# A change to a kernel

A Trainium2 kernel in raw Bass. Each change is traced through the code before it is run; then its result is given, and at the end why.

## The inputs

The reference program's inputs, by name, type and shape:

~~~text
x: float32 [1250, 768]
src: int32 [20000]
dst: int32 [20000]
L0_gnn_W1: float32 [768, 768]
L0_gnn_a_src1: float32 [8, 96]
L0_gnn_a_dst1: float32 [8, 96]
L0_gnn_b1: float32 [768]
L0_gnn_W2: float32 [768, 768]
L0_gnn_a_src2: float32 [1, 768]
L0_gnn_a_dst2: float32 [1, 768]
L0_gnn_b2: float32 [768]
L0_ffn_Wg: float32 [768, 4]
L0_ffn_bg: float32 [4]
L0_ffn_We: float32 [4, 768, 8]
L0_ffn_be: float32 [4, 8]
L0_ffn_W1: float32 [4, 8, 768, 384]
L0_ffn_b1: float32 [4, 8, 384]
L0_ffn_W2: float32 [4, 8, 384, 768]
L0_ffn_b2: float32 [4, 8, 768]
~~~

## The kernel

This version passes the check below. Parts that the changes do not touch are left out, as marked.

~~~python
import concourse.bass as bass
from concourse import mybir
from contextlib import ExitStack
F32 = mybir.dt.float32
F32R = mybir.dt.float32r
BF16 = mybir.dt.bfloat16
I32 = mybir.dt.int32
I16 = mybir.dt.int16
U16 = mybir.dt.uint16
ALU = mybir.AluOpType
ACT = mybir.ActivationFunctionType
AX = mybir.AxisListType
P = 128
N = 1250
NT = -(-N // P)
NP = NT * P
TAIL = N - (NT - 1) * P
D = 768
KD = D // P
HALF = D // 2
EDGES = 20000
EP = -(-EDGES // (2 * P))
# ... lines 23 to 29 left out
TW = D + E
# ... lines 31 to 48 left out
SLOPE = 0.2
LN_EPS = 1e-5
NOT_A_NEIGHBOUR = -1e30
PARTS = ((0, 512), (512, 512), (1024, 256))
# ... lines 53 to 57 left out
def node_features(nc, s, x, w1, edge_src, edge_dst, att1):
    with ExitStack() as ctx:
        def sb(name, shape, dt=F32):
            return ctx.enter_context(nc.sbuf_tensor(name, shape, dt))
        def sem(name):
            return semaphore(nc, s, name)
# ... lines 64 to 88 left out
        span = sb("span", [P, 2, 2 * NT])
# ... lines 90 to 103 left out
        pe_al, al_kept, pe_alc, stored = sem("pe_al"), sem("al_kept"), sem("pe_alc"), sem("stored")
        split_hi = sem("split_hi")
        id_done, stat_done = sem("id_done"), sem("stat_done")
        with nc.Block() as block:
# ... lines 108 to 138 left out
            def _(dve):
                step = [0]
                def then(ins):
                    step[0] += 1
                    ins.then_inc(dve_step, 1)
                    dve.wait_ge(dve_step, step[0])
# ... lines 145 to 224 left out
            def _(act):
# ... lines 226 to 235 left out
                with act.Fori(0, NT // 2) as i:
                    for u in range(2):
                        t = 2 * i + u
                        act.wait_ge(pe_xt, t + 1)
                        nc.scalar.activation(
                            s.x_t[:, bass.ds(t, 1), :, :].rearrange("p o (b k) n -> p (o b) (k n)", b=2),
                            ps_x[:, u, :, 0:HALF], ACT.Copy).then_inc(xt_kept, 1)
                for c, (at, width) in enumerate(PARTS):
                    act.wait_ge(pe_al, c + 1)
                    nc.scalar.activation(al_rows[:, at:at + width], ps_al[0:16, c, 0:width],
                                         ACT.Copy).then_inc(al_kept, 1)
            @block.tensor
            def _(pe):
# ... lines 249 to 260 left out
                nc.tensor.transpose(ps_m[0:1, 0:2 * NT], span_col[:, :],
                                    s.ident[0:2 * NT, 0:2 * NT]).then_inc(pe_edges, 1)
# ... lines 263 to 295 left out
                pe.wait_ge(al_kept, 3)
# ... lines 297 to 300 left out
def transform_and_count(nc, s):
    with ExitStack() as ctx:
        def sb(name, shape, dt=F32):
            return ctx.enter_context(nc.sbuf_tensor(name, shape, dt))
        def sem(name):
            return semaphore(nc, s, name)
# ... lines 307 to 317 left out
        best = sb("best", [P, 2, H1])
        ps_h = ctx.enter_context(nc.psum_tensor("ps_h", [P, 2, 512], F32))
        ps_c = ctx.enter_context(nc.psum_tensor("ps_c", [P, 3, 512], F32))
# ... lines 321 to 323 left out
        onehot_made, onehot_used, rel_made = sem("onehot_made"), sem("onehot_used"), sem("rel_made")
        counted, counts_kept, turned, turned_kept = sem("counted"), sem("counts_kept"), sem("turned"), sem("turned_kept")
        mask_made, maxed, best_kept = sem("mask_made"), sem("maxed"), sem("best_kept")
        mask_out = [sem("mask_out0"), sem("mask_out1")]
        with nc.Block() as block:
            @block.sync
            def _(sp):
                sp.dma_start(al_src[:, :, :].rearrange("p h n -> p (h n)"),
                             s.al_dram.ap()[0:H1, :].rearrange("(o h) n -> o (h n)", o=1)
                             .broadcast_to([P, H1 * NP])).then_inc(al_in, 16)
# ... lines 334 to 342 left out
            def _(pool):
                nc.gpsimd.memset(s.h_ext[:, :, :, C1:C1 + 1], 1.0).then_inc(ones_set, 1)
                with pool.Fori(0, NT // 2) as i:
                    for u in range(2):
                        t = 2 * i + u
                        pool.wait_ge(xhi_made, t + 1)
                        nc.gpsimd.tensor_tensor(
                            xt_lo[:, u, :], s.x_t[:, bass.ds(t, 1), :, :].rearrange("p o k n -> p (o k n)"),
                            xt_hi[:, u, :].bitcast(F32), ALU.subtract).then_inc(xlo_made, 1)
            @block.scalar
            def _(act):
# ... lines 354 to 356 left out
                with act.Fori(0, NT // 2) as i:
                    for u in range(2):
                        t = 2 * i + u
                        act.wait_ge(h_kept, t + 2)
                        nc.scalar.activation(
                            xt_hi[:, u, :], s.x_t[:, bass.ds(t, 1), :, :].rearrange("p o k n -> p (o k n)"),
                            ACT.Copy).then_inc(xhi_made, 1)
# ... lines 364 to 368 left out
                        nc.scalar.activation(counts[:, 1024:NP], ps_c[:, 2, 0:256], ACT.Copy).then_inc(counts_kept, 1)
# ... lines 370 to 380 left out
                        nc.scalar.activation(
                            s.count[:, 8:NT, bass.ds(t * P, P)],
                            ps_t[:, 2, 0:2 * P].rearrange("p (b n) -> p b n", n=P),
                            ACT.Copy).then_inc(turned_kept, 1)
            @block.vector
            def _(dve):
                nc.vector.memset(zeros[:, :], 0.0).then_inc(zeroed, 1)
                dve.sem_inc(mask_made, 1)
                made = dve.alloc_register("made_dve")
# ... lines 390 to 392 left out
                def one_hots(t, u):
                    nc.vector.tensor_scalar(dst_rel[:, u, :], s.dst_f[:, :], s.block_col[:, bass.ds(t, 1)],
                                            None, ALU.subtract).then_inc(rel_made, 1)
                    dve.wait_ge(rel_made, t + 1)
                    first = dve.value_load(s.ranges[0:1, bass.ds(t, 1)], min_val=0, max_val=EP - 1)
                    end = dve.value_load(s.ranges[0:1, bass.ds(t + NT, 1)], min_val=1, max_val=EP)
# ... lines 399 to 409 left out
                def largest(t, i, u, first=False):
                    dve.wait_ge(counts_kept, t + 2)
                    if not first:
                        dve.wait_ge(mask_out[u], 16 * i)
                    nc.vector.tensor_scalar(mask[:, u, :], counts[:, :], 0.0, NOT_A_NEIGHBOUR,
                                            ALU.is_equal, ALU.mult).then_inc(mask_made, 1)
                    dve.wait_ge(al_in, 16)
                    dve.wait_ge(mask_made, t + 2)
                    for h in range(H1):
                        if h >= 2:
                            dve.reg_add(freed, freed, 1)
                            now = dve.snap(freed)
                            dve.wait_ge(al_in, 16)
                            dve.wait_ge(maxed, now)
                        nc.vector.tensor_tensor_reduce(
                            junk[:, h % 2, :], mask[:, u, :], al_src[:, h, :], 1.0,
                            2.0 * NOT_A_NEIGHBOUR, ALU.add, ALU.max, best[:, u, h:h + 1]).then_inc(maxed, 1)
                    dve.reg_add(freed, freed, 2)
                    dve.wait_ge(maxed, (t + 1) * H1)
                    nc.vector.tensor_copy(s.al_max[:, bass.ds(t, 1), :].rearrange("p o h -> p (o h)"),
                                          best[:, u, :]).then_inc(best_kept, 1)
                    dve.wait_ge(best_kept, t + 1)
# ... lines 432 to 445 left out
            def _(pe):
                pe.sem_inc(onehot_used, HOTS)
                pe.wait_ge(zeroed, 1)
                made = pe.alloc_register("made_pe")
                pe.reg_mov(made, 0)
                with pe.Fori(0, NT // 2) as i:
                    for u in range(2):
                        t = 2 * i + u
                        first = pe.value_load(s.ranges[0:1, bass.ds(t, 1)], min_val=0, max_val=EP - 1)
                        end = pe.value_load(s.ranges[0:1, bass.ds(t + NT, 1)], min_val=1, max_val=EP)
# ... lines 456 to 490 left out
def attend_by_head(nc, s, bias1, w2, w2_t, att2):
    with ExitStack() as ctx:
        def sb(name, shape, dt=F32):
            return ctx.enter_context(nc.sbuf_tensor(name, shape, dt))
        def sem(name):
            return ctx.enter_context(nc.semaphore(name))
        RINGX = 4
        HIGH_AL = 2 * 32 + 2
        WIDE_AL = HIGH_AL + 32
        rel = sb("rel", [P, NT, 2, H1])
        top = sb("top", [P, 2, NT, H1])
        bend = sb("bend", [P, NT, H1])
# ... lines 503 to 506 left out
        steep, flat = (row_0[:, 0, :], row_1[:, 0, :]), (row_0[:, 1, :], row_1[:, 1, :])
        late = -(-2 * NP // D)
        score = sb("score", [P, RINGX, NP])
# ... lines 510 to 524 left out
        cols_made, rel_made, rel_turned, rel_kept, rel_out = (sem("cols_made"), sem("rel_made_2"), sem("rel_turned"),
                                                              sem("rel_kept"), sem("rel_out"))
        rows_in = [sem("rows_in0"), sem("rows_in1")]
        head_set, scored, exped, joined, mixed = (sem("head_set"), sem("scored"), sem("exped"), sem("joined"),
# ... lines 529 to 545 left out
        with nc.Block() as block:
            @block.sync
            def _(sp):
# ... lines 549 to 551 left out
                sp.wait_ge(rel_kept, 3)
                sp.dma_start(s.rel_dram.ap(), rel_rows[:, :]).then_inc(rel_out, 16)
                sp.wait_ge(rel_out, 16)
                def load_rows(h, u):
                    sp.dma_start(steep[u], s.rel_dram.ap()[h:h + 1, :].broadcast_to([P, NP])) \
                      .then_inc(rows_in[u], 16)
                    sp.dma_start(flat[u], s.rel_dram.ap()[h + H1:h + H1 + 1, :].broadcast_to([P, NP])) \
                      .then_inc(rows_in[u], 16)
                stored = [0]
                def store_g(h, u):
                    sp.wait_ge(elued, h + 3)
                    now = g_head[:, u, :].rearrange("p (t n) -> p t n", n=P)
                    for k in range(h * C1 // P, (h * C1 + C1 - 1) // P + 1):
                        a, b = max(h * C1, k * P), min(h * C1 + C1, k * P + P)
                        for first, end in (((0, 2), (2, NT)) if h == H1 - 1 else ((0, NT),)):
                            sp.dma_start(s.g[a - k * P:b - k * P, first:end, k, :],
                                         now[a - h * C1:b - h * C1, first:end, :]).then_inc(g_out, 16)
# ... lines 569 to 588 left out
                sp.dma_start(s.count_dram.ap(), s.count[:, :, :]).then_inc(count_out, 16)
                w2_rows = w2.rearrange("(k p) d -> p k d", p=P)
                sp.dma_start(w2_raw[:, late:KD, :], w2_rows[:, late:KD, :]).then_inc(w2_in, 16)
                for h in range(H1):
                    if h < H1 - 2:
                        sp.wait_ge(scored, (h + 1) * NT)
                        load_rows(h + 2, h % 2)
                    elif h == H1 - 2:
                        sp.wait_ge(scored, (H1 - 1) * NT)
# ... lines 598 to 607 left out
            def _(pool):
# ... lines 609 to 611 left out
                def stage_terms(h, u):
                    nc.gpsimd.tensor_copy(wa_now[:, u, :].rearrange("p (c w) -> p c w", w=WIDE_AL)[:, :, 0:2],
                                          wa[:, bass.ds(h, 1), :].broadcast_to([C1, 3, 2])).then_inc(wa_set, 1)
# ... lines 615 to 630 left out
            def _(act):
                act.wait_ge(rel_turned, 1)
                for c, (at, width) in enumerate(PARTS):
                    act.wait_ge(rel_turned, c + 1)
                    nc.scalar.activation(rel_rows[:, at:at + width], ps_r[0:16, 0:width],
                                         ACT.Copy).then_inc(rel_kept, 1)
                act.sem_inc(out_kept, 2)
                act.wait_ge(bias_in, 32)
                def keep_out(h, u):
                    act.wait_ge(mixed, (h + 1) * NT + 2)
                    act.wait_ge(elued, h + 1)
                    nc.scalar.activation(out_t[:, u, 0:1024].rearrange("p (a n) -> p a n", a=2),
                                         ps_o[u][0:C1 + 1, 0:2, :], ACT.Copy)
                    nc.scalar.activation(out_t[:, u, 1024:N], ps_o[u][0:C1 + 1, 2, 0:WID[2]],
                                         ACT.Copy).then_inc(out_kept, 1)
                def exp_out(h, u):
                    act.wait_ge(scaled, h + 3)
                    act.wait_ge(elued, h + 2)
                    nc.scalar.activation(neg_t[:, 0:N], out_t[0:C1, u, 0:N], ACT.Exp,
                                         bias=bias_col[:, bass.ds(h, 1)]).then_inc(neg_exped, 1)
                def head(h, i, u, first=False, last=False):
                    for t in range(NT):
                        slot = (2 * u + t) % RINGX
                        act.wait_ge(scored, h * NT + t + 1)
                        nc.scalar.activation(score[:, slot, 0:N], score[:, slot, 0:N], ACT.Exp,
                                             bias=s.al_col[:, t, bass.ds(h, 1)]).then_inc(exped, 1)
                        if t == 2 and not first:
                            keep_out(h - 1, 1 - u)
                        if t == 4 and first:
                            act.wait_ge(wa_summed, 1)
                            nc.scalar.activation(wa[:, :, :], ps_r[0:C1, 0:2 * H1]
                                                 .rearrange("p (k a) -> p k a", a=2), ACT.Copy).then_inc(wa_kept, 1)
                    if not first:
                        exp_out(h - 1, 1 - u)
                def split_w2(k):
                    nc.scalar.activation(s.w2_hi[:, k, :], w2_raw[:, k, :], ACT.Copy).then_inc(hi_made, 1)
# ... lines 667 to 676 left out
                for c, (at, width) in enumerate(PARTS):
                    nc.scalar.activation(s.rows[0:2, at:at + width], ps_al[32 * c:32 * c + 2, 0:width], ACT.Copy)
            @block.vector
            def _(dve):
                n = [0]
                def then(ins):
                    n[0] += 1
                    ins.then_inc(rel_made, 1)
                    dve.wait_ge(rel_made, n[0])
                src, dst = s.al_col[:, :, 0:H1], s.al_col[:, :, H1:2 * H1]
                then(nc.vector.tensor_tensor(top[:, 0], s.al_max[:, :, :], dst, ALU.add))
                then(nc.vector.scalar_tensor_tensor(top[:, 1], top[:, 0], SLOPE, top[:, 0], ALU.mult, ALU.max))
                then(nc.vector.scalar_tensor_tensor(top[:, 1], s.al_max[:, :, :], 0.5 * NOT_A_NEIGHBOUR, top[:, 1],
                                                    ALU.is_gt, ALU.mult))
                nc.vector.tensor_tensor(rel[:, :, 0, :], dst, top[:, 1], ALU.subtract)
                nc.vector.scalar_tensor_tensor(rel[:, :, 1, :], dst, SLOPE, top[:, 1], ALU.mult, ALU.subtract)
                nc.vector.tensor_scalar(bend[:, :, :], src, SLOPE - 1.0, None, ALU.mult).then_inc(cols_made, 1)
# ... lines 694 to 697 left out
                def make_score(h, t, u):
                    slot = (2 * u + t) % RINGX
                    dve.wait_ge(joined, h * NT + t + 1)
                    nc.vector.scalar_tensor_tensor(score[:, slot, 0:N], flat[u][:, 0:N], bend[:, t, bass.ds(h, 1)],
                                                   steep[u][:, 0:N], ALU.add, ALU.max).then_inc(scored, 1)
# ... lines 703 to 721 left out
                def head(h, i, u, first=False, last=False):
                    for t in range(NT):
                        if t < NT - 2:
                            make_score(h, t + 2, u)
                        elif not last:
                            if t == NT - 2:
                                dve.wait_ge(rows_in[1 - u], 32 * (i + u) + 32)
                            make_score(h + 1, t + 2 - NT, 1 - u)
                        slot = (2 * u + t) % RINGX
                        dve.wait_ge(exped, h * NT + t + 1)
                        dve.wait_ge(mixed, h * NT + t + 1)
                        nc.vector.scalar_tensor_tensor(prob[:, t % 2, 0:N], score[:, slot, 0:N], 1.0,
                                                       s.count[:, t, 0:N], ALU.min,
                                                       ALU.mult).then_inc(joined, 1)
                        if not first:
# ... lines 737 to 742 left out
                def split_w2(k):
                    dve.wait_ge(hi_made, k + 1)
                    nc.vector.tensor_tensor(s.w2_lo[:, k, :], w2_raw[:, k, :],
                                            s.w2_hi[:, k, :].bitcast(F32), ALU.subtract).then_inc(lo_made, 1)
                dve.wait_ge(bias_in, 32)
                dve.wait_ge(rows_in[0], 32)
                for t in range(2):
                    make_score(0, t, 0)
# ... lines 751 to 759 left out
            def _(pe):
# ... lines 761 to 763 left out
                nc.tensor.matmul(ps_al[0:HIGH_AL, :], wa_now[:, 0, 0:HIGH_AL],
                                 wa_now[:, 0, 0:1].broadcast_to([C1, 512]), start=True, stop=False)
                pe.wait_ge(cols_made, 1)
                for c, (at, width) in enumerate(PARTS):
                    if c:
                        pe.wait_ge(rel_kept, c)
                    for t in range(at // P, (at + width) // P):
                        last = nc.tensor.transpose(ps_r[0:16, t * P - at:(t + 1) * P - at],
                                                   rel[:, t, :, :].rearrange("p a h -> p (a h)"), s.ident[:, :])
                    last.then_inc(rel_turned, 1)
                pe.wait_ge(rel_kept, 3)
                pe.wait_ge(bias_in, 32)
                pe.wait_ge(cols_in, 16)
                for k in range(H1):
                    for j in range(KD):
                        last = nc.tensor.matmul(ps_r[0:C1, 2 * k:2 * k + 2], w2_cols[:, j, k * C1:(k + 1) * C1],
                                                att_col[:, j, :], start=(j == 0), stop=(j == KD - 1))
                last.then_inc(wa_summed, 1)
                def head(h, i, u, first=False, last=False):
                    pe.wait_ge(head_set, h + 1)
                    pe.wait_ge(out_kept, h + 1)
                    for t in range(NT):
                        pe.wait_ge(joined, h * NT + t + RINGX + 1)
                        for c in range(3):
                            turn = nc.tensor.matmul(ps_o[u][0:C1 + 1, c, 0:WID[c]], h_head[:, u, t, :],
                                                    prob[:, t % 2, 512 * c:512 * c + WID[c]],
                                                    start=(t == 0), stop=(t == NT - 1))
                        turn.then_inc(mixed, 1)
                    if not first:
                        add_terms(h - 1, 1 - u).then_inc(al_added, 1)
                def add_terms(h, u, last=False):
                    pe.wait_ge(wa_set, h + 1)
                    pe.wait_ge(elued, h + 3)
                    for c, (at, width) in enumerate(PARTS):
                        turn = nc.tensor.matmul(ps_al[0:HIGH_AL, 0:width],
                                                wa_now[:, u, c * HIGH_AL:(c + 1) * HIGH_AL],
                                                g_head[:, u, at:at + width], start=False,
                                                stop=(last and c == 2))
                    return turn
                over_heads(pe, head)
                add_terms(H1 - 1, 1, last=True).then_inc(al_summed, 1)
def second_layer(nc, s):
    with ExitStack() as ctx:
        def sb(name, shape, dt=F32):
# ... lines 808 to 822 stand in the diff
        bend = sb("bend2", [P, NT])
        ps = [ctx.enter_context(nc.psum_tensor(f"ps_h2{u}", [P, 2, 512], F32)) for u in range(2)]
        ps_all = ctx.enter_context(nc.psum_tensor("ps_all", [P, 3, 512], F32))
        ps_c = ctx.enter_context(nc.psum_tensor("ps_cols", [P, 512], F32))
        everywhere = ps_all[:, :, :].rearrange("p a n -> p (a n)")[:, 0:NP]
        mask_in = [sem(f"mask2_in{q}") for q in range(MASKS)]
# ... lines 829 to 876 stand in the diff
                    nc.scalar.activation(s.h2_hi[:, t, 0:D].rearrange("p (b d) -> p b d", b=2),
# ... lines 878 to 904 stand in the diff
                def then(ins):
                    n[0] += 1
                    ins.then_inc(step, 1)
                    dve.wait_ge(step, n[0])
                def largest(t):
                    dve.wait_ge(mask_in[t % MASKS], 16 * (t // MASKS + 1))
                    if t >= 2:
                        dve.wait_ge(maxed, t - 1)
# ... lines 913 to 966 stand in the diff
                last.then_inc(al_turned, 1)
                for c, (at, width) in enumerate(PARTS):
                    last = nc.tensor.matmul(ps_all[:, c, 0:width], s.ident[0:2, 0:1].broadcast_to([2, P]),
# ... lines 970 to 986 stand in the diff
                            for n, (a, b) in enumerate(((hi, s.w2_hi), (hi, s.w2_lo), (lo, s.w2_hi))):
                                last = nc.tensor.matmul(ps[t % 2][:, half, 0:HALF], a, b[:, k, at:at + HALF],
                                                        start=(k == 0 and n == 0),
                                                        stop=(k == KD - 1 and n == 2))
                    last.then_inc(summed, 1)
def mix_and_route(nc, s, x, bias2, wg, we, bg, be):
    with ExitStack() as ctx:
        def sb(name, shape, dt=F32):
            return ctx.enter_context(nc.sbuf_tensor(name, shape, dt))
        def sem(name):
            return ctx.enter_context(nc.semaphore(name))
        p_hi = sb("p_hi", [P, 2, NT, P], F32R)
        p_lo = sb("p_lo", [P, 2, NT, P], F32R)
        x_in_t = sb("x_in_t", [P, 2, D])
        x2 = sb("x2", [P, 2, D])
        xf = sb("xf", [P, 2, D])
        xf_t = sb("xf_t", [P, 2, KD, P])
        b_row = sb("b_row", [P, D])
        wr = sb("wr", [P, KD, RC])
        br = sb("br", [P, RC])
        zi = sb("zi", [P, 2, 2])
        stats = sb("stats2", [P, 2, 2, 6])
        mv = sb("mv2", [P, 2, 2])
        veps = sb("veps2", [P, 2, 1])
        half_neg = sb("half_neg", [P, 1])
        ahead = sb("ahead", [P, G, EG, EG], BF16)
        tied = sb("tied", [P, G, EG, EG], BF16)
        before = sb("before", [P, EG, EG], BF16)
        rstd = sb("rstd2", [P, 2, 1])
        ps_o = [ctx.enter_context(nc.psum_tensor(f"ps_mix{u}", [P, 2, 512], F32)) for u in range(2)]
        ps_x = ctx.enter_context(nc.psum_tensor("ps_xf", [P, 2, 512], F32))
# ... lines 1018 to 1029 left out
        with nc.Block() as block:
            @block.sync
            def _(sp):
                sp.dma_start(b_row[:, :], bias2.broadcast_to([P, D])).then_inc(br_in, 16)
                sp.dma_start(br[:, 0:G], bg.broadcast_to([P, G])).then_inc(br_in, 16)
                sp.dma_start(br[:, G:RC], be.broadcast_to([P, E])).then_inc(br_in, 16)
# ... lines 1036 to 1058 left out
            def _(pool):
# ... lines 1060 to 1062 left out
                nc.gpsimd.affine_select(out=before[:, :, :], in_=before[:, :, :], compare_op=ALU.is_gt, fill=0.0,
# ... lines 1064 to 1076 left out
            def _(act):
                def split(t, u):
                    nc.scalar.activation(p_hi[:, u], s.prob2[:, :, bass.ds(t * P, P)], ACT.Copy).then_inc(phi_made, 1)
                split(0, 0)
                split(1, 1)
                with act.Fori(0, NT // 2) as i:
                    for u in range(2):
                        t = 2 * i + u
                        act.wait_ge(mixed, t + 1)
                        nc.scalar.activation(p_hi[:, u], s.prob2[:, :, bass.ds((t + 2) % NT * P, P)],
                                             ACT.Copy).then_inc(phi_made, 1)
                        act.wait_ge(turned, t + 1)
                        nc.scalar.activation(xf_t[:, u].rearrange("p (b k) n -> p b (k n)", b=2),
                                             ps_x[:, :, 0:HALF], ACT.Copy).then_inc(xft_kept, 1)
            @block.vector
            def _(dve):
                def split(u):
                    nc.vector.tensor_tensor(p_lo[:, u], s.prob2[:, :, bass.ds(low_at[0], P)],
                                            p_hi[:, u].bitcast(F32), ALU.subtract).then_inc(plo_made, 1)
# ... lines 1096 to 1102 left out
                def then(ins):
                    ins.then_inc(stat, 1)
                    dve.reg_add(steps, steps, 1)
                    done = dve.snap(steps)
                    dve.wait_ge(br_in, 48)
                    dve.wait_ge(stat, done)
                def rank_experts(t):
                    el = s.el[:, bass.ds(t, 1), :].rearrange("p o (g e) -> p (o g) e", g=G)
                    wide = [P, G, EG, EG]
                    rival, own = el.unsqueeze(2).broadcast_to(wide), el.unsqueeze(3).broadcast_to(wide)
                    nc.vector.tensor_tensor(ahead[:, :, :, :], rival, own, ALU.is_gt)
                    then(nc.vector.tensor_tensor(tied[:, :, :, :], rival, own, ALU.is_equal))
                    then(nc.vector.tensor_tensor(tied[:, :, :, :], tied[:, :, :, :],
                                                 before[:, :, :].unsqueeze(1).broadcast_to(wide), ALU.mult))
# ... lines 1117 to 1121 left out
                def normalize(t, i, u, first=False):
# ... lines 1123 to 1127 left out
                    if not first:
# ... lines 1129 to 1141 left out
                    if not first:
                        dve.wait_ge(xf_out[u], 16 * i)
                    nc.vector.tensor_scalar(xf[:, u, :], x2[:, u, :], mv[:, u, 0:1], rstd[:, u, :],
                                            ALU.subtract, ALU.mult).then_inc(xf_made, 1)
# ... lines 1146 to 1156 left out
                normalize(0, 0, 0, first=True)
                normalize(1, 0, 1, first=True)
# ... lines 1159 to 1165 left out
            def _(pe):
                def mix(t, u, half, first=False):
                    if not first:
                        pe.wait_ge(x2_made, t - 1)
                    at = half * W2H
                    for k in range(NT):
                        hi, lo = p_hi[:, u, k, :], p_lo[:, u, k, :]
                        for n, (a, b) in enumerate(((hi, s.h2_hi), (hi, s.h2_lo), (lo, s.h2_hi))):
                            last = nc.tensor.matmul(ps_o[u][:, half, 0:W2H], a, b[:, k, at:at + W2H],
                                                    start=(k == 0 and n == 0),
                                                    stop=(k == NT - 1 and n == 2))
                    if half == 1:
                        last.then_inc(mixed, 1)
                def turn(t, u, first=False):
                    pe.wait_ge(xf_made, t + 1)
                    if not first:
# ... lines 1182 to 1196 left out
                def step(t, u, first=False, second=False):
# ... lines 1198 to 1219 left out
        last = nc.tensor.matmul(ps[:, 0:2 * NT], s.one_row[:, t, :],
                                s.token_now[:, t, :], start=(t == 0), stop=(t == NT - 1))
# ... lines 1222 to 1230 left out
def plan_experts(nc, s, w1, b1, w2, b2):
    with ExitStack() as ctx:
        def sb(name, shape, dt=F32):
            return ctx.enter_context(nc.sbuf_tensor(name, shape, dt))
        def sem(name):
            return ctx.enter_context(nc.semaphore(name))
        before_b = sb("g_before_b", [P, G, G], BF16)
        before = sb("g_before", [P, G, G])
# ... lines 1239 to 1277 left out
        consts, step, shifted, exped = sem("g_consts"), sem("g_step"), sem("g_shifted"), sem("g_exped")
# ... lines 1279 to 1282 left out
        with nc.Block() as block:
# ... lines 1284 to 1320 left out
            def _(act):
                act.wait_ge(shifted, 1)
                nc.scalar.activation(weight[:, :, :], weight[:, :, :], ACT.Exp)
                nc.scalar.activation(g_weight[:, :, :], g_weight[:, :, :], ACT.Exp).then_inc(exped, 1)
                for c, (at, width) in enumerate(PARTS):
                    act.wait_ge(turned, c + 1)
                    nc.scalar.activation(s.gates_hi[:, at:at + width], ps_t[0:E, c, 0:width],
                                         ACT.Copy).then_inc(kept, 1)
                act.wait_ge(b2_in, 16)
                nc.scalar.activation(s.b2_hi[:, :], b2_all[:, :], ACT.Copy).then_inc(kept, 1)
            @block.vector
            def _(dve):
                n = [0]
                def then(ins):
                    n[0] += 1
                    ins.then_inc(step, 1)
                    dve.wait_ge(step, n[0])
# ... lines 1338 to 1348 left out
                nc.vector.tensor_tensor(g_weight[:, :, :], gl, g_peak[:, :].unsqueeze(2).broadcast_to([P, NT, G]),
                                        ALU.subtract).then_inc(shifted, 1)
# ... lines 1351 to 1374 left out
                dve.wait_ge(exped, 1)
# ... lines 1376 to 1463 left out
def load_bias(eng, s, b1, e):
    eng.dma_start(s.b1_all[:, bass.ds(e % BRING, 1), :].rearrange("p o m -> p (o m)"),
                  b1[bass.ds(e, 1), :].broadcast_to([P, HID])).then_inc(s.b1_in, 16)
def load_first(eng, s, w1, e, piece):
    at = piece * PIECE
# ... lines 1469 to 1472 left out
    at = piece * PIECE
    eng.dma_start(s.raw2[:, bass.ds(e % WRING, 1), at:at + PIECE].rearrange("p o m -> p (o m)"),
                  w2[bass.ds(e * HID + piece * P, P), :]).then_inc(s.w2_in[piece], 16)
def run_experts(nc, s, w1, b1, w2):
    with ExitStack() as ctx:
        def sb(name, shape, dt=F32):
            return ctx.enter_context(nc.sbuf_tensor(name, shape, dt))
        def sem(name):
            return ctx.enter_context(nc.semaphore(name))
# ... lines 1482 to 1484 left out
        rows = sb("rows", [P, TW])
# ... lines 1486 to 1510 left out
        def over_tiles(eng, name, tile, alone=None):
            count = eng.alloc_register(name)
# ... lines 1513 to 1537 left out
        with nc.Block() as block:
            @block.sync
            def _(sp):
                def load(e, freed=None):
# ... lines 1542 to 1548 left out
                    for arrived, made, begin, w in ((w1_in, w1_lo_made, load_first, w1),
                                                    (w2_in, w2_lo_made, load_second, w2)):
                        for piece in range(3):
                            if freed is not None:
# ... lines 1553 to 1555 left out
                                sp.wait_ge(made, split)
# ... lines 1557 to 1571 left out
            def _(pool):
# ... lines 1573 to 1617 left out
                count = pool.alloc_register("pool_tiles")
# ... lines 1619 to 1655 left out
                to, made, rest = pool.snap(two_on), pool.snap(one_on), pool.snap(landed)
# ... lines 1657 to 1667 left out
            def _(act):
# ... lines 1669 to 1672 left out
                def weights(e, which):
                    raw, hi, arrived, made = ((raw1, w1_hi, w1_in, w1_hi_made), (raw2, w2_hi, w2_in, w2_hi_made))[which]
# ... lines 1675 to 1713 left out
            def _(dve):
# ... lines 1715 to 1720 left out
                def weights(e, part, pieces):
                    raw, hi, lo, halved, made = ((raw1, w1_hi, w1_lo, w1_hi_made, w1_lo_made),
# ... lines 1723 to 1836 left out
def finish(nc, s, out):
    with ExitStack() as ctx:
        def sb(name, shape, dt=F32):
            return ctx.enter_context(nc.sbuf_tensor(name, shape, dt))
        def sem(name):
            return ctx.enter_context(nc.semaphore(name))
# ... lines 1843 to 1848 left out
        with nc.Block() as block:
# ... lines 1850 to 1872 left out
            def _(dve):
                for t in range(NT):
                    dve.wait_ge(biased, t + 1)
                    dve.wait_ge(sums_in[t], 16)
                    rows = total[:, t, :].rearrange("p (b d) -> p b d", b=2)
                    nc.vector.tensor_tensor(rows, ps[t % 2][:, :, 0:HALF], rows, ALU.add).then_inc(added, 1)
def program(nc, x, edge_src, edge_dst, w1, att1, bias1, w2, w2_t, att2, bias2, wg, we, bg, be, ew1, eb1, ew2, eb2, out):
    s = Shared()
    s.early = []
    with ExitStack() as ctx:
        def sb(name, shape, dt=F32, where=ctx, side="left"):
            return where.enter_context(nc.sbuf_tensor(name, shape, dt, side=side))
        s.al_dram = nc.dram_tensor("al_dram", [2 * H1, NP], F32)
        s.mask_dram = nc.dram_tensor("mask_dram", [NT, P, NP], BF16)
        s.rel_dram = nc.dram_tensor("rel_dram", [2 * H1, NP], F32)
        s.z_dram = nc.dram_tensor("z_dram", [H1, N], F32)
        s.zi_dram = nc.dram_tensor("zi_dram", [H1, N], F32)
        s.count_dram = nc.dram_tensor("count_dram", [P, NT, NP], U16)
        s.sum_dram = nc.dram_tensor("sum_dram", [ROWS, D], F32)
        s.table = nc.dram_tensor("table", [ROWS, TW], F32)
        s.ident = sb("ident", [P, P])
        s.column = sb("column", [P, NP], I16)
        s.al_col = sb("al_col", [P, NT, 2 * H1])
        s.al2_col = sb("al2_col", [P, NT, 2])
# ... lines 1897 to 1908 left out
                s.count = sb("count", [P, NT, NP], U16, where=layer1, side="right")
# ... lines 1910 to 1913 left out
            s.prob2 = sb("prob2", [P, NT, NP], where=held)
# ... lines 1915 to 1926 left out
            s.h2_hi = sb("h2_hi", [P, NT, D + 4], F32R, where=layer2, side="right")
# ... lines 1928 to 1932 left out
        with ExitStack() as routing:
# ... lines 1934 to 1950 left out
            s.w1_in = [routing.enter_context(nc.semaphore(f"e_w1_in{piece}")) for piece in range(3)]
            s.w2_in = [routing.enter_context(nc.semaphore(f"e_w2_in{piece}")) for piece in range(3)]
# ... lines 1953 to 1999 left out
~~~

## The check

Each version is built for the chip and then run in the instruction-level simulator with its race detector on. The run must end, and the outputs must be finite and agree with the reference within bounds. A version can fail by a data race, a semaphore race, a deadlock, NaN or inf, wrong values, a read of memory that it has not written, or a refusal by the build. The simulator fills memory that was never written with NaN and refuses most reads of bytes that still belong to an earlier tile.

## Change 1, to the kernel above

~~~diff
--- before.py
+++ after.py
@@ -808,15 +808,24 @@
             return ctx.enter_context(nc.sbuf_tensor(name, shape, dt))
         def sem(name):
             return ctx.enter_context(nc.semaphore(name))
-        MASKS, COUNTS, EARLY = 6, 3, 3
+        MASKS, COUNTS, SCORES = 6, 3, 3
+        SPLIT = 4
+        EDGE = SPLIT * P
+        WIDE = NP - EDGE
+        SPANS = ((0, EDGE), (EDGE, WIDE))
+        UNITS = ([(0, t) for t in range(7)] + [(1, t) for t in range(4)]
+                 + [(0, 7), (1, 4), (1, 5), (1, 6), (0, 8), (1, 7), (0, 9), (1, 8), (1, 9)])
+        TURNS = {0: 2, 4: 3, 8: 4, 11: 5, 14: 6, 17: 7, 19: 8}
         g_hi = sb("g_hi", [P, 2, KD, P], F32R)
         g_lo = sb("g_lo", [P, 2, KD, P], F32R)
         work = sb("work", [P, 4 * NP])
         mask = work[:, 0:MASKS * NP // 2].bitcast(BF16).rearrange("p (r n) -> p r n", r=MASKS)
         junk = work[:, 3 * NP:4 * NP].bitcast(BF16).rearrange("p (r n) -> p r n", r=2)
-        steep, flat = work[:, 0:NP], work[:, NP:2 * NP]
-        score = work[:, 2 * NP:4 * NP].rearrange("p (r n) -> p r n", r=2)
-        count = sb("count2", [P, COUNTS, NP], U16)
+        near = sb("rows_near", [P, 2, EDGE])
+        far = work[:, 0:2 * WIDE].rearrange("p (r n) -> p r n", r=2)
+        steep, flat = (near[:, 0, :], far[:, 0, :]), (near[:, 1, :], far[:, 1, :])
+        score = work[:, 2 * NP:2 * NP + SCORES * WIDE].rearrange("p (r n) -> p r n", r=SCORES)
+        count = sb("count2", [P, COUNTS, WIDE], U16)
         best = sb("best2", [P, NT])
         top = sb("top2", [P, 2, NT])
         rel = sb("rel2", [P, NT, 2])
@@ -829,48 +838,56 @@
         count_in = [sem(f"count2_in{q}") for q in range(COUNTS)]
         al_turned, al_kept, al_spread, ones_set = (sem("al2_turned"), sem("al2_kept"), sem("al2_spread"),
                                                    sem("ones2_set"))
-        maxed, step, rel_turned, rel_kept, rel_out, rows_in = (sem("max2"), sem("e_step"), sem("rel2_turned"),
-                                                               sem("rel2_kept"), sem("rel2_out"), sem("rows2_in"))
+        maxed, step, rel_made, rel_turned, rel_kept = (sem("max2"), sem("e_step"), sem("rel2_made"),
+                                                       sem("rel2_turned"), sem("rel2_kept"))
+        rel_out, rows_in = sem("rel2_out"), [sem("rows2_in0"), sem("rows2_in1")]
         ghi_made, glo_made, summed, h_hi, h_lo = (sem("ghi_made"), sem("glo_made"), sem("h2_summed"),
                                                   sem("h2_hi_made"), sem("h2_lo_made"))
         scored, exped, made = sem("scored2"), sem("exped2"), sem("made2")
-        chain = 5
         with nc.Block() as block:
             @block.sync
             def _(sp):
+                def load_count(n):
+                    span, t = UNITS[n]
+                    at, width = SPANS[span]
+                    sp.dma_start(count[:, n % COUNTS, 0:width], s.count_dram.ap()[:, t, at:at + width]) \
+                      .then_inc(count_in[n % COUNTS], 16)
+                def spread_rows(span):
+                    at, width = SPANS[span]
+                    sp.wait_ge(rel_kept, (1, 3)[span])
+                    sp.dma_start(s.rel_dram.ap()[0:2, at:at + width], s.rows[0:2, at:at + width]).then_inc(rel_out, 16)
+                    sp.wait_ge(rel_out, 16 * span + 16)
+                    if span:
+                        sp.wait_ge(maxed, NT)
+                    sp.dma_start(steep[span], s.rel_dram.ap()[0:1, at:at + width].broadcast_to([P, width])) \
+                      .then_inc(rows_in[span], 16)
+                    sp.dma_start(flat[span], s.rel_dram.ap()[1:2, at:at + width].broadcast_to([P, width])) \
+                      .then_inc(rows_in[span], 16)
                 for t in range(MASKS):
                     sp.dma_start(mask[:, t, :], s.mask_dram.ap()[t]).then_inc(mask_in[t], 16)
-                for t in range(COUNTS):
-                    sp.dma_start(count[:, t, :], s.count_dram.ap()[:, t, :]).then_inc(count_in[t], 16)
+                for n in range(COUNTS):
+                    load_count(n)
                 for t in range(MASKS, NT):
                     sp.wait_ge(maxed, t - MASKS + 1)
                     sp.dma_start(mask[:, t - MASKS, :], s.mask_dram.ap()[t]).then_inc(mask_in[t - MASKS], 16)
-                sp.wait_ge(rel_kept, 3)
-                sp.dma_start(s.rel_dram.ap()[0:2, :], s.rows[0:2, :]).then_inc(rel_out, 16)
-                sp.wait_ge(rel_out, 16)
-                sp.wait_ge(maxed, NT)
-                sp.dma_start(steep, s.rel_dram.ap()[0:1, :].broadcast_to([P, NP])).then_inc(rows_in, 16)
-                sp.dma_start(flat, s.rel_dram.ap()[1:2, :].broadcast_to([P, NP])).then_inc(rows_in, 16)
-                for t in range(COUNTS, NT):
-                    sp.wait_ge(made, t - COUNTS + 1)
-                    sp.dma_start(count[:, t % COUNTS, :], s.count_dram.ap()[:, t, :]) \
-                      .then_inc(count_in[t % COUNTS], 16)
+                spread_rows(0)
+                spread_rows(1)
+                for n in range(COUNTS, 2 * NT):
+                    sp.wait_ge(made, n - COUNTS + 1)
+                    load_count(n)
             @block.gpsimd
             def _(pool):
                 nc.gpsimd.memset(s.h2_hi[:, :, D:D + 4].bitcast(F32), 0.0).then_inc(ones_set, 1)
                 nc.gpsimd.memset(s.h2_lo[:, :, D:D + 4].bitcast(F32), 0.0)
                 pool.wait_ge(ones_set, 1)
                 nc.gpsimd.memset(s.h2_hi[:, :, D:D + 1].bitcast(F32), 1.0).then_inc(ones_set, 1)
-                for t in range(NT):
-                    pool.wait_ge(ghi_made, t + 1)
-                    nc.gpsimd.tensor_tensor(g_lo[:, t % 2], s.g[:, t], g_hi[:, t % 2].bitcast(F32),
-                                            ALU.subtract).then_inc(glo_made, 1)
                 pool.wait_ge(ones_set, 2)
             @block.scalar
             def _(act):
                 def split_g(t):
                     if t >= 2:
                         act.wait_ge(summed, t - 1)
+                        act.wait_ge(glo_made, t - 1)
                     nc.scalar.activation(g_hi[:, t % 2], s.g[:, t], ACT.Copy).then_inc(ghi_made, 1)
                 def keep_h(t):
                     act.wait_ge(summed, t + 1)
@@ -878,27 +895,31 @@
                                          ps[t % 2][:, :, 0:HALF], ACT.Copy).then_inc(h_hi, 1)
                     if t + 2 < NT:
                         split_g(t + 2)
-                def exp(t):
-                    act.wait_ge(scored, t + 1)
-                    nc.scalar.activation(score[:, t % 2, :], score[:, t % 2, :], ACT.Exp,
-                                         bias=s.al2_col[:, t, 0:1]).then_inc(exped, 1)
+                def exp(n):
+                    span, t = UNITS[n]
+                    now = score[:, n % SCORES, 0:SPANS[span][1]]
+                    act.wait_ge(scored, n + 1)
+                    nc.scalar.activation(now, now, ACT.Exp, bias=s.al2_col[:, t, 0:1]).then_inc(exped, 1)
                 split_g(0)
                 act.wait_ge(al_turned, 1)
                 nc.scalar.activation(s.al2_col[:, :, :], ps_c[:, 0:2 * NT].rearrange("p (t a) -> p t a", a=2),
                                      ACT.Copy).then_inc(al_kept, 1)
                 split_g(1)
-                for t in range(EARLY):
-                    keep_h(t)
-                for c, (at, width) in enumerate(PARTS):
-                    act.wait_ge(rel_turned, c + 1)
+                keep_h(0)
+                act.wait_ge(rel_turned, 1)
+                nc.scalar.activation(s.rows[0:2, 0:EDGE], ps_c[0:2, 0:EDGE], ACT.Copy).then_inc(rel_kept, 1)
+                keep_h(1)
+                keep_h(2)
+                for c, (at, width) in enumerate(PARTS[1:]):
+                    act.wait_ge(rel_turned, c + 2)
                     nc.scalar.activation(s.rows[0:2, at:at + width], ps_all[0:2, c, 0:width],
                                          ACT.Copy).then_inc(rel_kept, 1)
-                for t in range(EARLY - 1):
-                    exp(t)
-                for t in range(EARLY, NT):
-                    exp(t - 1)
-                    keep_h(t)
-                exp(NT - 1)
+                for n in range(2 * NT + 1):
+                    if n < 2 * NT:
+                        exp(n)
+                    if n - 1 in TURNS and n > 1:
+                        keep_h(TURNS[n - 1])
+                keep_h(NT - 1)
             @block.vector
             def _(dve):
                 n = [0]
@@ -913,54 +934,82 @@
                     nc.vector.tensor_tensor_reduce(junk[:, t % 2, :], mask[:, t % MASKS, :], everywhere, 1.0,
                                                    2.0 * NOT_A_NEIGHBOUR, ALU.add, ALU.max,
                                                    best[:, t:t + 1]).then_inc(maxed, 1)
+                def relate(first, end):
+                    dve.wait_ge(maxed, end)
+                    src, dst, now = s.al2_col[:, first:end, 0], s.al2_col[:, first:end, 1], slice(first, end)
+                    then(nc.vector.tensor_tensor(top[:, 0, now], best[:, now], dst, ALU.add))
+                    then(nc.vector.scalar_tensor_tensor(top[:, 1, now], top[:, 0, now], SLOPE, top[:, 0, now],
+                                                        ALU.mult, ALU.max))
+                    then(nc.vector.scalar_tensor_tensor(top[:, 1, now], best[:, now], 0.5 * NOT_A_NEIGHBOUR,
+                                                        top[:, 1, now], ALU.is_gt, ALU.mult))
+                    nc.vector.tensor_tensor(rel[:, now, 0], dst, top[:, 1, now], ALU.subtract)
+                    nc.vector.scalar_tensor_tensor(rel[:, now, 1], dst, SLOPE, top[:, 1, now], ALU.mult,
+                                                   ALU.subtract).then_inc(rel_made, 1)
+                    then(nc.vector.tensor_scalar(bend[:, now], src, SLOPE - 1.0, None, ALU.mult))
+                def rest_g(t):
+                    dve.wait_ge(ghi_made, t + 1)
+                    nc.vector.tensor_tensor(g_lo[:, t % 2], s.g[:, t], g_hi[:, t % 2].bitcast(F32),
+                                            ALU.subtract).then_inc(glo_made, 1)
                 def rest_h(t):
                     dve.wait_ge(h_hi, t + 1)
                     nc.vector.tensor_tensor(s.h2_lo[:, t, 0:D].rearrange("p (b d) -> p b d", b=2),
                                             ps[t % 2][:, :, 0:HALF],
                                             s.h2_hi[:, t, 0:D].bitcast(F32).rearrange("p (b d) -> p b d", b=2),
                                             ALU.subtract).then_inc(h_lo, 1)
-                def make_score(t):
-                    if t >= 2:
-                        dve.wait_ge(made, t - 1)
-                    nc.vector.scalar_tensor_tensor(score[:, t % 2, :], flat, bend[:, t:t + 1], steep,
-                                                   ALU.add, ALU.max).then_inc(scored, 1)
-                def make_prob(t):
-                    dve.wait_ge(exped, t + 1)
-                    dve.wait_ge(count_in[t % COUNTS], 16 * (t // COUNTS + 1))
-                    if t >= NT - KD:
-                        dve.wait_ge(glo_made, -(-NP * (t + 1 - NT + KD) // D))
-                    nc.vector.scalar_tensor_tensor(s.prob2[:, t, :], score[:, t % 2, :], 1.0,
-                                                   count[:, t % COUNTS, :], ALU.min, ALU.mult).then_inc(made, 1)
+                def turn_over(t):
+                    rest_h(t)
+                    if t + 2 < NT:
+                        rest_g(t + 2)
+                def make_score(n):
+                    span, t = UNITS[n]
+                    if n >= SCORES:
+                        dve.wait_ge(made, n - SCORES + 1)
+                    dve.wait_ge(rows_in[span], 32)
+                    nc.vector.scalar_tensor_tensor(score[:, n % SCORES, 0:SPANS[span][1]], flat[span], bend[:, t:t + 1],
+                                                   steep[span], ALU.add, ALU.max).then_inc(scored, 1)
+                def make_prob(n):
+                    span, t = UNITS[n]
+                    at, width = SPANS[span]
+                    dve.wait_ge(exped, n + 1)
+                    dve.wait_ge(count_in[n % COUNTS], 16 * (n // COUNTS + 1))
+                    used = NP * t + at + width - NP * (NT - KD)
+                    if used > 0:
+                        dve.wait_ge(glo_made, -(-used // D))
+                    nc.vector.scalar_tensor_tensor(s.prob2[:, t, at:at + width], score[:, n % SCORES, 0:width], 1.0,
+                                                   count[:, n % COUNTS, 0:width], ALU.min, ALU.mult).then_inc(made, 1)
+                rest_g(0)
+                rest_g(1)
                 dve.wait_ge(al_spread, 1)
-                for t in range(4):
+                for t in range(SPLIT):
                     largest(t)
-                rest_h(0)
-                for t in range(4, 8):
+                dve.wait_ge(al_kept, 1)
+                relate(0, SPLIT)
+                for t in range(SPLIT, SPLIT + 2):
                     largest(t)
-                rest_h(1)
-                for t in range(8, NT):
+                turn_over(0)
+                for t in range(SPLIT + 2, SPLIT + 4):
                     largest(t)
-                dve.wait_ge(maxed, NT)
-                dve.wait_ge(al_kept, 1)
-                src, dst = s.al2_col[:, :, 0], s.al2_col[:, :, 1]
-                then(nc.vector.tensor_tensor(top[:, 0], best[:, :], dst, ALU.add))
-                then(nc.vector.scalar_tensor_tensor(top[:, 1], top[:, 0], SLOPE, top[:, 0], ALU.mult, ALU.max))
-                then(nc.vector.scalar_tensor_tensor(top[:, 1], best[:, :], 0.5 * NOT_A_NEIGHBOUR, top[:, 1],
-                                                    ALU.is_gt, ALU.mult))
-                then(nc.vector.tensor_tensor(rel[:, :, 0], dst, top[:, 1], ALU.subtract))
-                then(nc.vector.scalar_tensor_tensor(rel[:, :, 1], dst, SLOPE, top[:, 1], ALU.mult, ALU.subtract))
-                then(nc.vector.tensor_scalar(bend[:, :], src, SLOPE - 1.0, None, ALU.mult))
-                rest_h(EARLY - 1)
-                dve.wait_ge(rows_in, 32)
-                make_score(0)
-                for t in range(NT):
-                    if t + 1 < NT:
-                        make_score(t + 1)
-                    make_prob(t)
-                    if 1 <= t <= NT - EARLY:
-                        rest_h(EARLY - 1 + t)
+                turn_over(1)
+                for t in range(SPLIT + 4, NT):
+                    largest(t)
+                relate(SPLIT, NT)
+                turn_over(2)
+                for m in range(2):
+                    make_score(m)
+                for m in range(2 * NT):
+                    if m and m in TURNS:
+                        turn_over(TURNS[m])
+                    if m + 2 < 2 * NT:
+                        make_score(m + 2)
+                    make_prob(m)
+                rest_h(NT - 1)
             @block.tensor
             def _(pe):
+                def turn_rows(first, end, to):
+                    for b in range(first, end):
+                        last = nc.tensor.transpose(to[0:2, (b - first) * P:(b - first + 1) * P], rel[:, b, :],
+                                                   s.ident[:, :])
+                    last.then_inc(rel_turned, 1)
                 for t in range(NT):
                     last = nc.tensor.transpose(ps_c[:, 2 * t:2 * t + 2], s.rows[0:2, t * P:(t + 1) * P],
                                                s.ident[0:2, 0:2])
@@ -970,17 +1019,19 @@
                                             s.rows[0:2, at:at + width], start=True, stop=True)
                 last.then_inc(al_spread, 1)
                 for t in range(NT):
-                    if t == EARLY:
-                        pe.wait_ge(step, chain)
-                        for c, (at, width) in enumerate(PARTS):
-                            for b in range(at // P, (at + width) // P):
-                                last = nc.tensor.transpose(ps_all[0:2, c, b * P - at:(b + 1) * P - at], rel[:, b, :],
-                                                           s.ident[:, :])
-                            last.then_inc(rel_turned, 1)
+                    if t == 1:
+                        pe.wait_ge(al_kept, 1)
+                        pe.wait_ge(rel_made, 1)
+                        turn_rows(0, SPLIT, ps_c)
                     pe.wait_ge(glo_made, t + 1)
                     if t >= 2:
                         pe.wait_ge(h_lo, t - 1)
                     for half in range(2):
+                        if t == 3 and half:
+                            pe.wait_ge(maxed, NT)
+                            pe.wait_ge(rel_made, 2)
+                            turn_rows(SPLIT, 2 * SPLIT, ps_all[:, 0, :])
+                            turn_rows(2 * SPLIT, NT, ps_all[:, 1, :])
                         at = half * HALF
                         for k in range(KD):
                             hi, lo = g_hi[:, t % 2, k, :], g_lo[:, t % 2, k, :]
~~~

### Trace

1. Hunks, in diff order.
   - Buffers: `work` is recut. `near` [P,2,512] F32 is new, `far` is `work` floats 0..1535, `score` is three slots of 768 at floats 2560..4863, and `count` shrinks to [P,3,768] U16. `UNITS` and `TURNS` are new.
   - Semaphores: `rel_made` is added, `rows_in` becomes a pair, `chain` and `EARLY` go.
   - Sync: count loads per unit, and `spread_rows` twice.
   - Pool: the `g_lo` subtraction leaves. Scalar: `split_g` also waits on `glo_made`, rows are kept in three pieces, and `exp` and `keep_h` are interleaved.
   - Vector: `relate`, `rest_g`, `turn_over`, and scores and probabilities per unit.
   - Tensor: row transposes at t=1 into `ps_c`, and at t=3 between the halves into `ps_all` banks 0 and 1.

2. Does `UNITS` cover each piece once? Indices 0..6 are (0,0..6), 7..10 are (1,0..3), 11 (0,7), 12..14 (1,4..6), 15 (0,8), 16 (1,7), 17 (0,9), 18 (1,8), 19 (1,9). Twenty units fill columns 0..511 and 512..1279 of all ten tiles, so `s.prob2` is fully written.

3. Does the recut `work` collide with live masks? The masks are floats 0..3839 and junk is 3840..5119. `far` lies over mask slots 0..2, and `spread_rows(1)` has `sp.wait_ge(maxed, NT)` before its loads. `score` covers mask slots 4 and 5 and most of junk. Its first writer, `make_score(0)`, follows `relate(SPLIT, NT)`, which waits `maxed` 10. Every mask DMA was awaited by `largest`. `near` is its own tensor, so `spread_rows(0)` needs no `maxed` wait. Net growth is 4096 − 3072 = 1024 bytes per partition; the total cannot be formed from the printed lines.

4. Start-up. Vector begins with `rest_g(0)` and `rest_g(1)`, needing `ghi_made` 2. Scalar runs `split_g(0)`, waits `al_turned`, copies `al2_col`, then runs `split_g(1)`. Tensor emits `al_turned` and `al_spread` before any wait on `glo_made`. No cycle there.
   Vector then does `largest` 0..3 and waits `al_kept`. `relate(0, 4)` reads `best[:, 0:4]` behind `maxed` 4 and `al2_col` behind `al_kept`. Each chained read of `top` follows a `then`.

5. Does one `rel_made` increment cover both `rel` writes? Only the second carries it. The Trainium skill's Vector engine page says the next operation does not start until the pipe empties, and its PSUM page calls that queue strict FIFO, so the first write is finished when the second completes. Neither reads the other's output, so the stale-read warning does not apply. `bend` goes through `then`.

6. Tensor at t=1: `pe.wait_ge(al_kept, 1)` frees `ps_c` from the Scalar read, and `rel_made` 1 supplies `rel[:, 0:4]`. Four transposes fill 512 columns, one bank. Scalar copies it after `rel_turned` 1, and Tensor does not write `ps_c` again. Could that wait lock? `relate(0, 4)` needs only `al_spread` and earlier work; no.
   The copy overwrites `s.rows`, whose Tensor reads precede the transposes in order.

7. Tensor at t=3, half 1: half 0's group has ended with `stop`. `maxed` 10 frees `ps_all`, `rel_made` 2 gives tiles 4..9. Blocks 4..7 fill bank 0, blocks 8..9 fill 256 columns of bank 1. Scalar's `PARTS[1:]` reads bank 0 on `rel_turned` 2 and bank 1 on 3, while Tensor is in another bank.
   Reaching it: `turn_over(0)` needs `summed` 1, and `turn_over(1)` needs `summed` 2. `relate(4, 10)` follows. Tensor's t=3 needs `glo_made` 4 and `h_lo` 2, both from `turn_over(1)`. It closes.

8. Rows through DRAM. `spread_rows(0)` waits `rel_kept` 1, writes columns 0..511, waits `rel_out` 16, then loads two broadcasts. `spread_rows(1)` waits `rel_kept` 3 and `rel_out` 32; its DRAM columns 512..1279 are disjoint from the first loads. Each `rows_in` waits for the full 32 of its own pair, so a partial count cannot satisfy it.

9. Are the `g` buffers safe without Pool? `split_g(t)` for t≥2 waits `summed` t−1 (Tensor finished with tile t−2) and `glo_made` t−1 (Vector finished with that `g_hi`). `rest_g(t)` waits `ghi_made` t+1, so overwriting `g_lo` inherits the `summed` wait. Tensor's `glo_made` t+1 implies the matching `g_hi`. `ps[t % 2]` reuse is held by `h_lo` t−1, which follows Scalar's read through `h_hi`.

10. Interleaving of the unit loop. Scalar does `keep_h(3)` after `exp(5)`, 4 after 9, 5 after 12, 6 after 15, 7 after 18, 8 after 19, then 9. Vector asks for 3 at m=4, when `make_score(5)` was issued at m=3. At m=8 score 9 came at m=7, at m=11 score 12 at m=10, at m=14 score 15 at m=13, at m=17 score 18 at m=16, and at m=19 score 19 at m=17. Every needed score precedes the wait.
    Tensor's t=9 wants `glo_made` 10 and `h_lo` 8, both from `turn_over(7)` at m=17. The tail `rest_h(9)` follows `keep_h(9)`.

11. Slots. `make_score(3)` waits `made` 1, supplied at m=0. `make_score(m + 2)` waits `made` m, supplied by the previous trip. For n=19 it waits 17, reached at m=16. `load_count(3)` waits `made` 1 and refills slot 0. `make_prob(3)` waits that slot's 32, and n=19, slot 1, waits 16·7=112, its seventh load. Widths agree on both sides.

12. Does `prob2` overwrite `g` too soon? The formula places `g` at float 5120 of `prob2`; the allocation lines are left out, but both the old and new expressions agree on this. Before m=0, `glo_made` can reach 5. Unit 5 (0,5) uses 1792 floats and waits 3; unit 6 waits 4. Unit 11 (0,7) uses 4352 and waits 6, with 8 issued by m=11. Unit 15 uses 5632 and waits 8, with 9 issued. Unit 17 uses 6912 and waits 9, with 10 issued; unit 19 waits 10. Units (1,0..3) give at most 0. No wait asks for a later `rest_g`, and `glo_made` also implies that Scalar has read the tile.

13. Operands and names. `rest_g` is a Vector subtraction from SBUF with an F32R output, full partitions on all operands. `relate` uses SBUF only. The parameter `n` of `make_score` shadows, without replacing, the list that `then` uses. All removed `EARLY` and `chain` uses go with their definitions. PSUM is still 4+3+1 banks.

14. Weighing: no unordered access or circular wait was found. The riskiest new access is the piecewise `prob2` write over unread `g`, closed by `dve.wait_ge(glo_made, -(-used // D))` together with the `TURNS` order. What remains is the unseen SBUF total, with 1 KiB of growth, and two extra semaphores. The forecast is that the version passes.

Verdict before the run: it passes the check (chance of passing: 85 in 100).

### Result

The version passed the check. It also gave the right result on a Trainium2 chip.

## Why change 1 passed

A near version read memory that it had not written, or went out of bounds:

~~~text
RuntimeError: Attempt to read data for sbuf tensor h2_hi (id: 78) accessed memory that's potentially conflicting with
  - count (line 1934, 
~~~

From that version to this one:

~~~diff
--- before.py
+++ after.py
@@ -915,6 +915,7 @@
                     nc.scalar.activation(s.rows[0:2, at:at + width], ps_all[0:2, c, 0:width],
                                          ACT.Copy).then_inc(rel_kept, 1)
-                for n in range(2 * NT):
-                    exp(n)
+                for n in range(2 * NT + 1):
+                    if n < 2 * NT:
+                        exp(n)
                     if n - 1 in TURNS and n > 1:
                         keep_h(TURNS[n - 1])
~~~

The weakest place is the last tile turn. `TURNS` has the key 19 for tile 8, and Scalar acts one trip late, on `n - 1 in TURNS`, so `keep_h(8)` comes only at n=20. `range(2 * NT + 1)` supplies that trip, and `if n < 2 * NT` keeps `exp` from running on a twenty-first unit. Ten `keep_h` calls then match ten `rest_h` calls.

The near version stopped at n=19. The keys 4, 8, 11, 14 and 17 were served, but 19 was not, so `keep_h(8)` never ran, while Vector still did `turn_over(8)` at m=19. Scalar went on to `keep_h(NT - 1)`, and that increment made `h_hi` 9. This is the count `rest_h(8)` waits for, so Vector read columns 0 to D of `s.h2_hi` tile 8 with no write behind them. The message names `h2_hi` against `count`, an earlier tensor also on the right side; that `rest_h(8)` was the reader is likely, as no instruction is named. `rest_h(9)` would then have waited for a tenth `h_hi` (not run).

The rule comes from the code: a semaphore counts calls, not tiles, so a skipped call lets a later one meet the wait. The message shows the unwritten read.

The trace in hindsight. Step 10 decided it: its "8 after 19" is the call made at n=20, and the other pairs recount correctly. It did not say that this call hangs on the extra trip.

Step 5 is false in "the next operation does not start until the pipe empties" taken as general: the Vector engine page adds that an operation not held starts earlier. Strict FIFO and the single `rel_made` remain as its argument.

The numbers in steps 3, 11 and 12 recount correctly. Steps 12 and 14 leaned on left-out allocation lines; the passing build settles the space doubt, and the run on the chip gave the right result.

To carry over. When one engine follows a shared schedule one trip behind another, run its last trip by hand and check that the final key is reached; count the calls on both sides, since a later call's increment can stand in for a missing one.
